# A change to a kernel

A Trainium2 kernel in raw Bass. Each change is traced through the code before it is run; then its result is given, and at the end why.

## The inputs

From the reference program:

~~~python
kernel_name = 'mk_gnn_ffn_d1_gnn_r8_944a0f'
~~~

The reference program's inputs, by name, type and shape:

~~~text
x: float32 [1250, 512]
src: int32 [40000]
dst: int32 [40000]
L0_gnn_W1: float32 [512, 256]
L0_gnn_b1: float32 [256]
L0_gnn_W2: float32 [256, 512]
L0_gnn_b2: float32 [512]
L0_ffn_W_gate: float32 [512, 8]
L0_ffn_b_gate: float32 [8]
L0_ffn_W_thr: float32 [512, 1]
L0_ffn_b_thr: float32 [1]
L0_ffn_W_exp: float32 [8, 512, 512]
L0_ffn_b_exp: float32 [8, 512]
~~~

## The kernel

This version passes the check below. Parts that the changes do not touch are left out, as marked.

~~~python
from contextlib import ExitStack
import concourse.bass as bass
from concourse import mybir
ALU = mybir.AluOpType
ACT = mybir.ActivationFunctionType
AX_X = mybir.AxisListType.X
F32 = mybir.dt.float32
F16 = mybir.dt.float16
I32 = mybir.dt.int32
I16 = mybir.dt.int16
ds = bass.ds
LN_EPS = 1e-5
MAX_THRESHOLD = 0.25
WSCALE = 64.0
def gnn_moe(nc, x, src, dst, W1, b1, W2, b2, Wg, bg, Wt, bt, We, be, out):
    N, D = x.shape
    C = W1.shape[1]
    NE = src.shape[0]
    EXP = We.shape[0]
    TILES = 10
    R = N // TILES
    KD = D // 128
    KC = C // 128
    EP = 125
    GJ = 4
    ROWS = NE // (EP * GJ)
    CH = ROWS * GJ
    WIN = 12
    HI = 10
    LO = 125
    SW = HI * LO
    POS = WIN * HI
    SEG = 126
    SEGS = 2
    HOT = SEGS * SEG
    REC = 2 * SEGS
    SHIFT = 128 - SEG
    NG = 54
    NV = 2 * NG
    CAP = 6
    RINGS = 5
    LAG = 5
    SUM_LAG = 7
    FIXED = ((1, 2, (6, 6)), (2, 1, (4, 4)))
    LOOP = ((1, (5, 5), 0), (2, (4, 4), 0), (3, (6,), 11), (4, (5,), 9), (5, (4,), 7), (10, (6,), 5), (13, (5,), 4),
            (30, (4,), 3), (NG - 1, (3,), 2), (NG, (2,), 0))
    FRONT = max(behind for g, parts, behind in LOOP)
    PADS = max(n * sum(parts) for g, n, parts in FIXED) + 2 * max(sum(parts) + behind for g, parts, behind in LOOP)
    CHUNKS = FRONT + CH + PADS
    WORD = 4096
    ROUND = 12582912.0
    G1 = EXP + 1
    BANK = 512
    assert R * TILES == N and SW == N and CH * EP == NE and LO == R and POS <= SEG and LO <= SEG
# ... lines 55 to 57 left out
    with ExitStack() as ctx:
        def sb(name, shape, dt=F32):
            return ctx.enter_context(nc.sbuf_tensor(name, shape, dt))
        def sem(name):
            return ctx.enter_context(nc.semaphore(name))
        ps_g = ctx.enter_context(nc.psum_tensor("ps_g", [128, 5 * BANK], F32))
        ps_w = [ctx.enter_context(nc.psum_tensor(f"ps_w{i}", [128, BANK], F32)) for i in range(2)]
        ps_a = ctx.enter_context(nc.psum_tensor("ps_a", [128, BANK], F32))
        g_view = ps_g[:, 0:KC * SW].rearrange("p (c s) -> p c s", c=KC)
        RING = 4
# ... lines 68 to 71 left out
        YS = len(ps_y)
        ps_first = ps_exp + [ps_w[0][0:R, :], ps_a[0:R, :], ps_w[1][0:R, :]]
        FIRST_AT = (0, 1, 2, 3, 4, 5, 6, 0, 1, 4)
        FILL_AT = TILES - RING
        PAIRS = TILES // 2
        UNITS = PAIRS * (EXP - 1)
        H = D // 2
        ps_y4 = [ps_g[:, 4 * BANK:5 * BANK], ps_g[:, 3 * BANK:4 * BANK], ps_a[:, :], ps_w[1][:, :]]
        ps_x3 = [ps_g[:, 2 * BANK:3 * BANK], ps_g[:, 0:BANK], ps_g[:, BANK:2 * BANK]]
        Y_AFTER = (1, 4, 6, 7)
        X_AFTER = (3, 8, 9)
        ps_spare = ps_w[0]
        BLOCKS = 7
# ... lines 85 to 89 left out
        TABLE = (NV - 4) * POS + SEG
        PIECE = 700
        PIECES = -(-TABLE // PIECE)
        PIECES_AHEAD = 5
# ... lines 94 to 103 left out
        ones = sb("ones", [128, 128])
# ... lines 105 to 108 left out
        b1_all = sb("b1_all", [R, C])
        b1_col = sb("b1_col", [128, KC])
        b1_wide = sb("b1_wide", [128, KC, R])
# ... lines 112 to 139 left out
        HOTS = 8
# ... lines 141 to 147 left out
        XTS = 4
# ... lines 149 to 152 left out
        counts = [sb(f"counts{i}", [128, 2 * LO]) for i in range(RINGS)]
        late = sb("late", [128, 4 * SW])
        a_t = [late[0:R, i * SW:(i + 1) * SW] for i in range(3)]
# ... lines 156 to 162 left out
        KB = 3 * EXP
# ... lines 164 to 170 left out
        W_GROUPS = ((0, 4), (4, 8), (8, TILES))
# ... lines 172 to 174 left out
        S_SLOTS = 3
# ... lines 176 to 207 left out
        w1_in, b1_in, w2_in, b2_in = sem("w1_in"), sem("b1_in"), sem("w2_in"), sem("b2_in")
# ... lines 209 to 220 left out
        r_scaled, b1_ready, b2_done, b2_ready = sem("r_scaled"), sem("b1_ready"), sem("b2_done"), sem("b2_ready")
# ... lines 222 to 225 left out
        win_done, win_out = sem("win_done"), sem("win_out")
        win_moved = [sem(f"win_moved{q}") for q in range(RINGS)]
        a_summed = sem("a_summed")
        g_done = sem("g_done")
# ... lines 230 to 245 left out
        mask_ready, be_hi_done, be_ready, bias_zeroed = sem("mask_ready"), sem("be_hi_done"), sem("be_ready"), sem("bias_zeroed")
        w_hi_done, w_3_ready, w_turned, w_t_ready, bias_done = (sem("w_hi_done"), sem("w_3_ready"), sem("w_turned"),
                                                                sem("w_t_ready"), sem("bias_done"))
        ln1_warm = sem("ln1_warm")
        CONSTS = 9
        SLOTS = TILES
        NORM_AT = {0: 2, 1: 4, 2: 5, 3: 6, 4: 7}
        RSTD_AT = {1: 0, 3: 1, 5: 2, 6: 3, 7: 4}
        MOMENTS_AHEAD = 4
        LAST_SLOT = {2: 0, 4: 1, 5: 2, 6: 3, 7: 4, 8: 5, 9: 6}
        turn_bank = [ps_g[:, (3 + k) * BANK:(4 + k) * BANK] for k in range(2)]
        r_bank = [ps_g[0:R, (1 + k) * BANK:(1 + k) * BANK + C] for k in range(2)]
        mean_bank = ps_g[:, 2 * BANK:2 * BANK + C]
        G_PARTS = ((0, 1), (1, 5), (5, TILES))
        SUMS_AT = {9: 0, 10: 1, 11: 2}
        tokens = [slice(i * R, (i + 1) * R) for i in range(TILES)]
        def windows_of(g):
            return (2 * g,) if g in (0, 1, NG - 1) else (2 * g, 2 * g + 1)
        def row_of(v):
            return WIN * (v // 2) if v < 4 else WIN * (v - 2)
        def fixed_of(g):
            return next(((n, tuple((0, m) for m in parts)) for end, n, parts in FIXED if g < end), (0, ()))
        def loop_of(g):
            parts = next(parts for end, parts, behind in LOOP if g < end)
            return tuple((s, m) for s in range(len(windows_of(g))) for m in parts)
        def size_of(parts):
            return sum(m for s, m in parts if s == 0)
        def stage_of(g):
            return g + sum(n for end, n, parts in FIXED if end <= g)
        def hot_at(stage, p):
            return 2 * (stage % 4) + p
        def group_rows(fill, *rows):
            a = 0
            for end, parts, behind in LOOP:
                n, ahead = sum(parts), fixed_of(a)[0] * size_of(fixed_of(a)[1])
                value_of = {"add_a": (n - 1) / 2.0 - CH - ahead, "add_b": (n - 1) / 2.0 - CH - ahead - behind, "first_b": float(behind),
                            "inv": 1.0 / n, "size": float(n * REC * WORD), "base": float((FRONT + CH + ahead) * REC * (WORD + 1))}
                for row, name in rows:
                    fill(row, value_of[name], a, end)
                a = end
        def behind_of(g):
            return next(behind for end, parts, behind in LOOP if g < end)
        def table_part(g):
            return -(-(row_of(windows_of(g)[-1]) * HI + SEG) // PIECE)
        MOVES, MOVED, MOVED_BY, LAST = [], [], {}, {}
# ... lines 291 to 299 left out
            MOVES.append(moves)
            total[g % RINGS] += 16 * len(moves)
            MOVED.append(total[g % RINGS])
            for s, a, z, tile, at in moves:
                LAST[tile] = g
                MOVED_BY[tile] = list(total)
        def moved(eng, tile):
            for q in range(RINGS):
                eng.wait_ge(win_moved[q], MOVED_BY[tile][q])
        PRODUCT, READ = {}, {}
        for t in range(UNITS + 1):
            for name, u in (("P1", t), ("P7", t - 1), ("P2", t), ("P3", t - 1), ("P6", t), ("P4", t - 1), ("P5", t)):
                if 0 <= u < UNITS:
# ... lines 313 to 316 left out
        def expert_of(u):
            return 1 + u // PAIRS
        block = ctx.enter_context(nc.Block())
        @block.sync
        def _(sp):
            sp.dma_start(dst_i[:, :, :], dst.rearrange("(g j e) -> g j e", j=GJ, e=EP)).then_inc(dst_in, 16)
            sp.dma_start(src_i[:, :, :], src.rearrange("(g j e) -> g j e", j=GJ, e=EP)).then_inc(src_in, 16)
            for j in range(TILES // 2):
                if j == 1:
                    sp.dma_start(w1_sb[:, :, :], W1.rearrange("(k p) c -> p k c", p=128)).then_inc(w1_in, 16)
                sp.dma_start(x_sb[0:112, 2 * j:2 * j + 2, :],
                             x[2 * j * R:(2 * j + 2) * R, :].rearrange("(t p) d -> p t d", p=R)[0:112, :, :]).then_inc(x_in[j], 16)
            sp.dma_start(b1_all[:, :], b1.partition_broadcast(R)).then_inc(b1_in, 16)
            sp.dma_start(b1_col[:, :], b1.rearrange("(c p) -> p c", p=128), allow_slow_non_contiguous=True).then_inc(b1_in, 16)
            def load_expert(e):
                sp.dma_start(stage[e % 2][:, :].rearrange("p (k f) -> p k f", k=KD),
                             We[e, :, :].rearrange("(k p) f -> p k f", p=128)).then_inc(we_in[e % 2], 16)
            sp.dma_start(w2_sb[:, :, :], W2.rearrange("(k p) c -> p k c", p=128)).then_inc(w2_in, 16)
            sp.dma_start(b2_sb[:, :], b2.partition_broadcast(R)).then_inc(b2_in, 16)
            sp.dma_start(wg_sb[:, :, 0:EXP], Wg.rearrange("(k p) c -> p k c", p=128)).then_inc(wg_in, 16)
            sp.dma_start(wg_sb[:, :, EXP:G1], Wt.rearrange("(k p) c -> p k c", p=128),
                         allow_slow_non_contiguous=True).then_inc(wg_in, 16)
            sp.dma_start(bg_sb[:, 0:EXP], bg.partition_broadcast(R)).then_inc(bg_in, 16)
            sp.dma_start(bg_sb[:, EXP:G1], bt.partition_broadcast(R)).then_inc(bg_in, 16)
            load_expert(0)
            load_expert(1)
            begun = 2
            for g in range(NG):
                q = g % RINGS
                sp.wait_ge(win_out, g + 1)
                for s, a, z, tile, at in MOVES[g]:
                    if tile > begun:
                        begun = tile
                        sp.wait_ge(g_done, tile - 2)
                        sp.wait_ge(a_summed, max(tile - 3, 1))
                    sp.dma_start(a_t[tile % 3][at:at + z - a, :].rearrange("p (h l) -> p h l", h=HI),
                                 counts[q][SHIFT + a * HI:SHIFT + z * HI, s * LO:(s + 1) * LO]).then_inc(win_moved[q], 16)
            sp.wait_ge(we_lo_done, 1)
            load_expert(2)
            sp.wait_ge(y_done, TILES)
            for r in range(3):
                sp.dma_start(be_in3[r * EXP:(r + 1) * EXP, :], be[:, :]).then_inc(be_in, 16)
            for e in range(3, EXP):
                sp.wait_ge(wb_lo_done, BLOCKS * (e - 2))
                load_expert(e)
            for u in range(UNITS - PAIRS, UNITS):
                for name, i in (("P3", 2 * (u % PAIRS)), ("P4", 2 * (u % PAIRS) + 1)):
                    sp.wait_ge(acc_step, READ[name, u])
                    sp.dma_start(out[i * R:i * R + 112, :], x_sb[0:112, i, :]).then_inc(out_sent, 16)
            sp.wait_ge(out_sent, 32 * TILES)
        @block.gpsimd
        def _(pool):
            nc.gpsimd.memset(ident[:, :], 0.0).then_inc(const_base, 1)
            nc.gpsimd.memset(ones[:, :], 1.0).then_inc(const_ready, 1)
            nc.gpsimd.memset(eps[:, :], LN_EPS).then_inc(const_ready, 1)
            nc.gpsimd.iota(base_row[:, 0:4], pattern=[[WIN, 2], [2 * N, 2]], base=0, channel_multiplier=0,
# ... lines 373 to 392 left out
            def fill(row, value, a, z):
                nc.gpsimd.memset(row[:, a:z], value).then_inc(rows_ready, 1)
# ... lines 395 to 402 left out
            def block_sums(e):
                w = stage[e % 2][:, :].rearrange("p (k f) -> p k f", k=KD)
                b11, b12, b21, b22 = w[:, 0:2, 0:H], w[:, 0:2, H:D], w[:, 2:4, 0:H], w[:, 2:4, H:D]
                pool.wait_ge(we_in[e % 2], 16 * (e // 2 + 1))
                pool.wait_ge(wb_lo_done, BLOCKS * (e - 1))
                nc.gpsimd.tensor_tensor(t_sum[:, T1 - T1, :, :], b12, b11, ALU.subtract).then_inc(t_added, 1)
                nc.gpsimd.tensor_tensor(t_sum[:, T3 - T1, :, :], b22, b12, ALU.subtract).then_inc(t_added, 1)
                pool.wait_ge(t_added, 4 * (e - 1) + 1)
                nc.gpsimd.tensor_tensor(t_sum[:, T2 - T1, :, :], b22, t_sum[:, T1 - T1, :, :], ALU.subtract).then_inc(t_added, 1)
                pool.wait_ge(t_added, 4 * (e - 1) + 3)
                nc.gpsimd.tensor_tensor(t_sum[:, T4 - T1, :, :], b21, t_sum[:, T2 - T1, :, :], ALU.subtract).then_inc(t_added, 1)
# ... lines 414 to 440 left out
        def _(act):
            def load_rest(k, a, z):
                act.dma_start(x_sb[112:R, a:z, :], x.rearrange("(t p) d -> p t d", p=R)[112:R, a:z, :]).then_inc(x_rest[k], 16)
            act.wait_ge(const_ready, 2)
            nc.scalar.activation(std1[:, 0:1], eps[0:R, :], ACT.Sqrt).then_inc(ln1_warm, 1)
            def moments(i):
                act.wait_ge(x_in[i // 2], 16)
                act.wait_ge(x_rest[min(i // 2, 1)], 16)
                nc.scalar.activation(moment_out[:, :], x_sb[:, i, :], ACT.Copy, scale=-1.0 / D,
                                     accum_out=minus_mean1[:, i:i + 1]).then_inc(ln1_mean, 1)
                act.wait_ge(ln1_mean, i + 1)
                nc.scalar.activation(moment_out[:, :], x_sb[:, i, :], ACT.Square, bias=minus_mean1[:, i:i + 1], scale=1.0,
                                     accum_out=squares1[:, i:i + 1]).then_inc(ln1_squares, 1)
                act.wait_ge(ln1_squares, i + 1)
                nc.scalar.activation(std1[:, i:i + 1], squares1[:, i:i + 1], ACT.Sqrt, bias=eps[0:R, :], scale=1.0 / D).then_inc(ln1_std, 1)
            def turned(i):
                act.wait_ge(x_turned, i + 1)
                if i >= XTS:
                    act.wait_ge(r_done, i - XTS + 1)
                nc.scalar.activation(x_t[i % XTS][:, :, :], turn_bank[i % 2].rearrange("p (k t) -> p k t", k=KD)[:, :, 0:R],
                                     ACT.Copy).then_inc(x_t_ready, 1)
            def rectified(i):
                act.wait_ge(r_done, i + 1)
                act.wait_ge(ln1_rstd, i // 2 + 1)
                nc.scalar.activation(r_sb[:, i, :], r_bank[i % 2], ACT.Copy, scale=rstd1[:, i:i + 1]).then_inc(r_scaled, 1)
            def block_out(g):
                q = g % RINGS
                if g >= RINGS:
                    act.wait_ge(win_moved[q], MOVED[g - RINGS])
                act.wait_ge(win_done, g + 1)
                cols = LO * len(windows_of(g))
                nc.scalar.activation(counts[q][:, 0:cols], ps_w[g % 2][:, 0:cols], ACT.Copy).then_inc(win_out, 1)
            def table(k):
                a, z = k * PIECE, min((k + 1) * PIECE, TABLE)
                nc.scalar.activation(places_all[:, a:z], places_all[:, 0:z - a], ACT.Identity, bias=piece_base[:, k:k + 1],
                                     scale=1.0).then_inc(places_ready, 1)
            load_rest(0, 0, 2)
            load_rest(1, 2, TILES)
            act.wait_ge(places_ready, 2)
            for k in range(1, 1 + PIECES_AHEAD):
                table(k)
            act.wait_ge(self_base, 2)
            act.wait_ge(const_ready, CONSTS)
            for a in (0, WIN):
                at = LO if a == 0 else 2 * LO + WIN
                nc.scalar.activation(self_lo[0:2 * WIN, at:at + WIN], ident[0:2 * WIN, a:a + WIN], ACT.Copy).then_inc(self_ready, 1)
            key_view = keys[:, FRONT * REC:(FRONT + CH) * REC].rearrange("p (c t) -> p c t", t=REC)
            act.wait_ge(keys_turned, 1)
            nc.scalar.activation(key_view[:, :, 0:2], ps_w[0][0:EP, 0:CH].unsqueeze(2).broadcast_to([EP, CH, 2]),
                                 ACT.Copy).then_inc(keys_placed, 1)
            act.wait_ge(keys_turned, 2)
            nc.scalar.activation(key_view[:, :, 2:REC], ps_w[1][0:EP, 0:CH].unsqueeze(2).broadcast_to([EP, CH, 2]),
                                 ACT.Copy).then_inc(keys_placed, 1)
            turned(0)
            turned(1)
            for i in range(MOMENTS_AHEAD):
                moments(i)
            turned(2)
            turned(3)
            for k in range(SLOTS):
                if k + MOMENTS_AHEAD < TILES:
                    moments(k + MOMENTS_AHEAD)
                if k > 0:
                    rectified(k - 1)
                if k + XTS < TILES:
                    turned(k + XTS)
                if k in LAST_SLOT:
                    block_out(LAST_SLOT[k])
            rectified(TILES - 1)
            act.wait_ge(b1_in, 32)
            nc.scalar.activation(b1_all[:, :], b1_all[:, :], ACT.Copy, scale=-1.0).then_inc(b1_ready, 1)
            for c in range(KC):
                nc.scalar.activation(b1_wide[:, c, :], ones[:, 0:R], ACT.Copy, scale=b1_col[:, c:c + 1]).then_inc(b1_ready, 1)
            def high_blocks(e, n):
                w = stage[e % 2][:, :].rearrange("p (k f) -> p k f", k=KD)
                hi = wb_hi[e % 2]
                if n == 0:
                    act.wait_ge(we_in[e % 2], 16 * (e // 2 + 1))
                    if e == 2:
                        act.wait_ge(exp_done, TILES)
                    if e > 2:
                        act.wait_ge(product_done, PRODUCT["P4", PAIRS * (e - 2) - 1])
                    nc.scalar.activation(hi[:, B11, :, :], w[:, 0:2, 0:H], ACT.Copy, scale=WSCALE).then_inc(wb_hi_done, 1)
                if n == 1:
                    nc.scalar.activation(hi[:, B21:B22 + 1, :, :].rearrange("p q k f -> p k q f"),
                                         w[:, 2:4, :].rearrange("p k (q f) -> p k q f", q=2), ACT.Copy, scale=WSCALE).then_inc(wb_hi_done, 1)
                if n == 2:
                    act.wait_ge(t_added, 4 * e)
                    nc.scalar.activation(hi[:, T1:T4 + 1, :, :], t_sum[:, :, :, :], ACT.Copy, scale=WSCALE).then_inc(wb_hi_done, 1)
            for g in range(max(LAST_SLOT.values()) + 1, NG):
                block_out(g)
                if PIECES_AHEAD + g - max(LAST_SLOT.values()) < PIECES:
                    table(PIECES_AHEAD + g - max(LAST_SLOT.values()))
                if g in (38, 40, 42):
                    high_blocks(1, (g - 38) // 2)
                if g == 33:
                    act.wait_ge(we_in[0], 16)
                    nc.scalar.activation(we_hi, stage[0][:, :], ACT.Copy, scale=WSCALE).then_inc(we_hi_done, 1)
                if g == 35:
                    act.wait_ge(wg_in, 32)
                    nc.scalar.activation(wg_2[:, :, 0:G1], wg_sb[:, :, :], ACT.Copy, scale=WSCALE).then_inc(wg_hi_done, 1)
            act.wait_ge(g_done, TILES)
            for a, z in G_PARTS:
                nc.scalar.activation(g_sb[:, :, a * R:z * R], g_view[:, :, a * R:z * R], ACT.Copy).then_inc(g_out, 1)
            def deviation(i):
                act.wait_ge(ln2_mv, i + 1)
                nc.scalar.activation(std2[:, i:i + 1], mv2[:, i, 1:2], ACT.Sqrt, bias=eps[0:R, :], scale=1.0).then_inc(ln2_std, 1)
            def norm(i):
                act.wait_ge(ln2_shift, i + 1)
                if i >= 2:
                    act.wait_ge(xn2_turned, i - 1)
                nc.scalar.activation(xn[i % 2][:, :], x_sb[:, i, :], ACT.Identity, bias=shift2[:, i:i + 1],
                                     scale=rstd2[:, i:i + 1]).then_inc(xn2_ready, 1)
            def turn(i):
                act.wait_ge(xn2_turned, i + 1)
                turned_x = ps_t[i % 2][:, :].rearrange("p (k t) -> p k t", k=KD)[:, :, 0:R]
                nc.scalar.activation(xt[:, :, tokens[i]], turned_x, ACT.Copy).then_inc(xt_ready, 1)
                nc.scalar.activation(xhi[:, :, tokens[i]], turned_x, ACT.Copy).then_inc(xhi_ready, 1)
            def high_sums(j):
                act.wait_ge(s_pads, 1 + S_SLOTS)
                act.wait_ge(s_added, 4 * (j + 1))
                nc.scalar.activation(s_hi[:, j, :, :, :], s_sum[j % S_SLOTS], ACT.Copy).then_inc(s_hi_done, 1)
# ... lines 563 to 597 left out
        def _(dve):
            def fill(row, value, a, z):
                nc.vector.memset(row[:, a:z], value).then_inc(rows_ready, 1)
# ... lines 601 to 661 left out
            def rstd(j):
                dve.wait_ge(ln1_std, 2 * j + 2)
                nc.vector.reciprocal(rstd1[:, 2 * j:2 * j + 2], std1[:, 2 * j:2 * j + 2]).then_inc(ln1_rstd, 1)
            def centre():
                dve.wait_ge(w1_mean, 1)
                nc.vector.scalar_tensor_tensor(out=w1_sb[:, :, :], in0=mean_bank.unsqueeze(1).broadcast_to([128, KD, C]),
                                               scalar=-1.0 / D, in1=w1_sb[:, :, :], op0=ALU.mult, op1=ALU.add).then_inc(w1_ready, 1)
            def first_norm(n):
                if n == 0:
                    centre()
                if n in RSTD_AT:
                    rstd(RSTD_AT[n])
            def places_of(v, n):
                base = places_all[0:EP, 0:SEG]
                return bass.AP(base.tensor, base.offset, [list(base.ap[0]), [0, n], [row_of(v) * HI, SEGS], [2, SEG // 2], [1, 2]])
            def compare(g):
                word = dve.snap(word_reg)
                dve.wait_ge(places_ready, 1 + table_part(g))
                if g == 0:
                    dve.wait_ge(pads_ready, 2)
                windows = windows_of(g)
                def one_step(stage, parts, k, ahead):
                    for p, (s, n) in enumerate(parts):
                        key_at = nc.s_assert_within(
                            k + (s * behind_of(g) + sum(m for r, m in parts[:p] if r == s) - ahead) * REC, 0, (CHUNKS - n) * REC,
                            skip_runtime_bounds_check_because="the table's steps begin at or behind a group's first chunk, the pads hold the rest")
                        if p == 0:
                            dve.wait_ge(hot_used, dve.snap(need_reg))
                        nc.vector.tensor_tensor(hot[hot_at(stage, p)][:, 0:n, :].rearrange("p c (k x j) -> p c k x j", k=SEGS, j=2),
                                                places_of(windows[s], n),
                                                keys[:, ds(key_at, n * REC)].rearrange("p (c k j) -> p c k j", k=SEGS, j=2).unsqueeze(3)
                                                .broadcast_to([EP, n, SEGS, SEG // 2, 2]),
                                                ALU.is_equal).then_inc(hot_ready[p], 1)
                def step_done():
                    dve.reg_add(turn_reg, turn_reg, 1)
                    dve.reg_add(need_reg, turn_reg, 1)
                stage = stage_of(g)
                steps, parts = fixed_of(g)
                for f in range(steps, 0, -1):
                    dve.reg_add(need_reg, end_reg[stage % 4], 1)
                    one_step(stage, parts, word % WORD, f * size_of(parts))
                    step_done()
                    dve.reg_mov(end_reg[stage % 4], turn_reg)
                    stage = stage + 1
                    first_norm(NORM_AT[g] - f)
                parts = loop_of(g)
                step = size_of(parts) * REC
                dve.reg_add(need_reg, end_reg[stage % 4], 1)
                with dve.Fori(word % WORD, word // WORD, step) as k:
                    one_step(stage, parts, k, 0)
                    if g + 1 < NG:
                        dve.reg_load(word_reg, wtab[0:1, g + 1:g + 2])
                    step_done()
                dve.reg_mov(end_reg[stage % 4], turn_reg)
            def column_sum(i):
                moved(dve, i)
                if i > 1:
                    dve.wait_ge(a_summed, i - 1)
                nc.vector.tensor_tensor(a_sum, a_t[0] if i == 1 else a_sum, a_t[i % 3], ALU.add).then_inc(a_summed, 1)
            def block_sum(q):
                w = stage[1][:, :].rearrange("p (k f) -> p k f", k=KD)
                b11, b12, b21, b22 = w[:, 0:2, 0:H], w[:, 0:2, H:D], w[:, 2:4, 0:H], w[:, 2:4, H:D]
                if q == T1:
                    dve.wait_ge(we_in[1], 16)
                    nc.vector.tensor_tensor(t_sum[:, T1 - T1, :, :], b12, b11, ALU.subtract).then_inc(t_added, 1)
                if q == T3:
                    nc.vector.tensor_tensor(t_sum[:, T3 - T1, :, :], b22, b12, ALU.subtract).then_inc(t_added, 1)
                if q == T2:
                    dve.wait_ge(t_added, 1)
                    nc.vector.tensor_tensor(t_sum[:, T2 - T1, :, :], b22, t_sum[:, T1 - T1, :, :], ALU.subtract).then_inc(t_added, 1)
                if q == T4:
                    dve.wait_ge(t_added, 3)
                    nc.vector.tensor_tensor(t_sum[:, T4 - T1, :, :], b21, t_sum[:, T2 - T1, :, :], ALU.subtract).then_inc(t_added, 1)
            def raise_to_bias(half):
                a, z = half * TILES // 2, (half + 1) * TILES // 2
                dve.wait_ge(b1_ready, 1 + KC)
                dve.wait_ge(r_scaled, TILES)
                nc.vector.tensor_tensor(r_sb[:, a:z, :], r_sb[:, a:z, :], b1_all[:, :].unsqueeze(1).broadcast_to([R, z - a, C]),
                                        ALU.max).then_inc(r_ready, 1)
            RAISE_AT = {10: 0, 13: 1}
            SUM_AT = {5: T1, 6: T3, 7: T2, 8: T4}
            COLUMNS_AT = {LAST[i] + SUM_LAG: i for i in range(1, TILES - 2)}
            for g in range(NG):
                compare(g)
                if g in NORM_AT:
                    first_norm(NORM_AT[g])
                if g in SUM_AT:
                    block_sum(SUM_AT[g])
                if g in RAISE_AT:
                    raise_to_bias(RAISE_AT[g])
                if g in COLUMNS_AT:
                    column_sum(COLUMNS_AT[g])
# ... lines 754 to 760 left out
            def low_block(e, q):
                w = stage[e % 2][:, :].rearrange("p (k f) -> p k f", k=KD)
                of = {B11: w[:, 0:2, 0:H], B21: w[:, 2:4, 0:H], B22: w[:, 2:4, H:D]}
                dve.wait_ge(wb_hi_done, 3 * (e - 1) + (1 if q == B11 else 2 if q <= B22 else 3))
                nc.vector.scalar_tensor_tensor(out=wb_lo[e % 2][:, q, :, :], in0=of[q] if q <= B22 else t_sum[:, q - T1, :, :],
                                               scalar=WSCALE, in1=wb_hi[e % 2][:, q, :, :],
                                               op0=ALU.mult, op1=ALU.subtract).then_inc(wb_lo_done, 1)
# ... lines 768 to 807 left out
            def low_sums(j):
                dve.wait_ge(s_hi_done, j + 1)
                nc.vector.tensor_tensor(s_lo[:, j, :, :, :], s_sum[j % S_SLOTS], s_hi[:, j, :, :, :],
                                        ALU.subtract).then_inc(s_lo_done, 1)
            s = [0]
            def step(ins):
                ins.then_inc(gate_step, 1)
                s[0] = s[0] + 1
                dve.wait_ge(gate_step, s[0])
            def per_tile(col):
                return col[:, :].unsqueeze(2).broadcast_to([R, TILES, EXP])
# ... lines 819 to 850 left out
            def add_first(i):
                dve.wait_ge(exp_done, i + 1)
                nc.vector.scalar_tensor_tensor(out=x_sb[:, i, :], in0=ps_first[FIRST_AT[i]], scalar=weight_s[:, 0, i:i + 1],
                                               in1=x_sb[:, i, :], op0=ALU.mult, op1=ALU.add).then_inc(acc_step, 1)
            def add_bias(i):
                dve.wait_ge(bias_done, i + 1)
                nc.vector.tensor_tensor(x_sb[:, i, :], ps_spare[0:R, :], x_sb[:, i, :], ALU.add).then_inc(bias_added, 1)
            def add_product(name, u, bank, i, a, z, at):
                dve.wait_ge(product_done, PRODUCT[name, u])
                dve.wait_ge(acc_step, READ[name, u] - 2)
                nc.vector.scalar_tensor_tensor(out=x_sb[:, i, a:z], in0=bank[0:R, at:at + z - a],
                                               scalar=weight_s[:, expert_of(u), i:i + 1], in1=x_sb[:, i, a:z],
                                               op0=ALU.mult, op1=ALU.add).then_inc(acc_step, 1)
# ... lines 864 to 918 left out
        def _(pe):
# ... lines 920 to 932 left out
            def turn_x(i):
                if i % 2 == 0:
                    pe.wait_ge(x_in[i // 2], 16)
                if i in (0, 2):
                    pe.wait_ge(x_rest[i // 2], 16)
                if i >= 2:
                    pe.wait_ge(x_t_ready, i - 1)
                for k in range(KD):
                    t = nc.tensor.transpose(turn_bank[i % 2][:, k * 128:k * 128 + R], x_sb[:, i, k * 128:(k + 1) * 128], ident[0:R, 0:R])
                t.then_inc(x_turned, 1)
# ... lines 943 to 955 left out
            def hidden(i):
                if i == 0:
                    pe.wait_ge(w1_ready, 1)
                if i >= 2:
                    pe.wait_ge(r_scaled, i - 1)
                pe.wait_ge(x_t_ready, i + 1)
                for k in range(KD):
                    z = nc.tensor.matmul(r_bank[i % 2], x_t[i % XTS][:, k, :], w1_sb[:, k, :], start=(k == 0), stop=(k == KD - 1))
                z.then_inc(r_done, 1)
            cuts = [(c, max(c * SW, k * BANK), min((c + 1) * SW, (k + 1) * BANK))
                    for c in range(KC) for k in range(5) if max(c * SW, k * BANK) < min((c + 1) * SW, (k + 1) * BANK)]
            def aggregate(i, first, last, closes=None):
                if first == 0:
                    moved(pe, i)
                    if i == 0:
                        pe.wait_ge(r_scaled, TILES)
                    pe.wait_ge(r_ready, 1 if i < TILES // 2 else 2)
                for n, (c, a, z) in enumerate(cuts[first:last]):
                    opens = i == 0 and (first + n == 0 or a // BANK != cuts[first + n - 1][1] // BANK)
                    g = nc.tensor.matmul(ps_g[:, a:z], r_sb[:, i, c * 128:(c + 1) * 128], a_t[i % 3][:, a - c * SW:z - c * SW],
                                         start=opens, stop=False, skip_group_check=True)
                    if n == 0 and closes is not None:
                        g.then_inc(win_done, 1)
                if last == len(cuts):
                    g.then_inc(g_done, 1)
            turn_reg = pe.alloc_register("pe_turn")
            pe.reg_mov(turn_reg, 1)
            slot = [0]
            def next_slot():
                k = slot[0]
                if k == 0:
                    turn_x(2)
                    turn_x(3)
                if k < SLOTS:
                    hidden(k)
                    if k + XTS < TILES:
                        turn_x(k + XTS)
                slot[0] = k + 1
            def self_entries(g):
                bank = ps_w[g % 2]
                cols = LO * len(windows_of(g))
                row = row_of(2 * g)
                tile, at = row // R, row % R
                last = min(row + WIN * len(windows_of(g)), N)
                whole = last <= (tile + 1) * R
                rows = 128 if whole else (tile + 1) * R - row
                nc.tensor.matmul(bank[:, 0:cols], self_pos[0:rows, HI - 1 - tile:HI - 1 - tile + 128],
                                 self_lo[0:rows, LO - at:LO - at + cols], start=True, stop=False, skip_group_check=True)
                if not whole:
                    a = 0 if rows <= WIN else LO
                    nc.tensor.matmul(bank[:, a:cols], self_pos[:, HI - 2 - tile:HI - 2 - tile + 128],
                                     self_lo[:, 2 * LO - at + a:2 * LO - at + cols], start=False, stop=False, skip_group_check=True)
            def count(g):
                bank = ps_w[g % 2]
                if g >= 2:
                    pe.wait_ge(win_out, g - 1)
                self_entries(g)
                def one_step(stage, parts):
                    turn = pe.snap(turn_reg)
                    for p, (s, n) in enumerate(parts):
                        one_hots = hot[hot_at(stage, p)]
                        pe.wait_ge(hot_ready[p], turn)
                        for c in range(n):
                            mm = nc.tensor.matmul(bank[:, s * LO:(s + 1) * LO], one_hots[:, c, HOT - 128:HOT], one_hots[:, c, 0:LO],
                                                  start=False, stop=False, skip_group_check=True)
                    mm.then_inc(hot_used, 1)
                    pe.reg_add(turn_reg, turn_reg, 1)
                stage = stage_of(g)
                steps, parts = fixed_of(g)
                for f in range(steps):
                    one_step(stage, parts)
                    stage = stage + 1
                    next_slot()
                with pe.Fori(0, pe.value_load(wtab[0:1, NG + g:NG + g + 1])):
                    one_step(stage, loop_of(g))
            pe.wait_ge(self_ready, 4)
            begins = [LAST[i] + LAG for i in range(TILES)]
            pieces = {}
            for i in range(TILES - 1):
                for n in range(len(cuts)):
                    pieces.setdefault(begins[i] + min(n, 4), []).append((i, n))
            for g in range(NG):
                count(g)
                if g not in pieces:
                    nc.tensor.matmul(ps_w[g % 2][:, 0:2], zeros[0:1, 0:128], zeros[0:1, 0:2], start=False, stop=True,
                                     skip_group_check=True).then_inc(win_done, 1)
                    next_slot()
                else:
                    i, n = pieces[g][0]
                    aggregate(i, n, n + len(pieces[g]), closes=g)
            for g in sorted(pieces):
                if g >= NG:
                    aggregate(TILES - 2, pieces[g][0][1], pieces[g][-1][1] + 1)
            aggregate(TILES - 1, 0, 2)
            pe.wait_ge(w2_in, 16)
            pe.wait_ge(b1_ready, 1 + KC)
            pe.wait_ge(win_out, NG)
            for c in range(KC):
                b = nc.tensor.matmul(ps_w[1][0:R, :], b1_wide[:, c, :], w2_sb[:, c, :], start=(c == 0), stop=(c == KC - 1))
            b.then_inc(b2_done, 1)
            pe.wait_ge(a_summed, TILES - 1)
            for i in range(TILES):
                dg = nc.tensor.matmul(ps_a[0:R, i:i + 1], a_sum[:, i * R:(i + 1) * R], ones[0:R, 0:1], start=True, stop=True)
            dg.then_inc(deg_done, 1)
            aggregate(TILES - 1, 2, len(cuts))
            def y_tile(i):
                pe.wait_ge(g_out, 1 + sum(i >= z for a, z in G_PARTS))
                if i >= YS:
                    pe.wait_ge(x1_ready, i - YS + 1)
                elif i >= 1:
                    pe.wait_ge(g_out, len(G_PARTS))
                for c in range(KC):
                    y = nc.tensor.matmul(ps_y[i % YS], g_sb[:, c, tokens[i]], w2_sb[:, c, :], start=(c == 0), stop=(c == KC - 1))
                y.then_inc(y_done, 1)
            def turn(i):
                pe.wait_ge(xn2_ready, i + 1)
                if i == 1:
                    pe.wait_ge(b2_ready, 1)
                if i > 1:
                    pe.wait_ge(xhi_ready, i - 1)
                if i == 0:
                    pe.wait_ge(deg_ready, 1)
                for k in range(KD):
                    t = nc.tensor.transpose(ps_t[i % 2][:, k * 128:k * 128 + R], xn[i % 2][:, k * 128:(k + 1) * 128], ident[0:R, 0:R])
                t.then_inc(xn2_turned, 1)
            def gate(i):
                pe.wait_ge(xlo_ready, i + 1)
                if i == 0:
                    pe.wait_ge(wg_lo_done, 1)
                    pe.wait_ge(g_out, len(G_PARTS))
                for k in range(KD):
                    nc.tensor.matmul(ps_gate[:, i, :], xhi[:, k, tokens[i]], wg_2[:, k, :], start=(k == 0), stop=False,
                                     skip_group_check=True)
                for k in range(KD):
                    gt = nc.tensor.matmul(ps_gate[:, i, 0:G1], xlo[:, k, tokens[i]], wg_2[:, k, 0:G1], start=False,
                                          stop=(k == KD - 1), skip_group_check=True)
                gt.then_inc(gate_done, 1)
# ... lines 1093 to 1124 left out
            def tile_of(i, k):
                at = k * N + i * R
                return split[:, at:at + 128], split[:, KD * N + at:KD * N + at + 128]
            def sum_of(j, c, k):
                return s_hi[:, j, c, k, :], s_lo[:, j, c, k, :]
            def product(u, halves, q, out_cols, opens):
                par = expert_of(u) % 2
                for k, (hi_x, lo_x) in enumerate(halves):
                    nc.tensor.matmul(out_cols, hi_x, wb_hi[par][:, q, k, :], start=(opens and k == 0), stop=False, skip_group_check=True)
                    nc.tensor.matmul(out_cols, hi_x, wb_lo[par][:, q, k, :], start=False, stop=False, skip_group_check=True)
                    mm = nc.tensor.matmul(out_cols, lo_x, wb_hi[par][:, q, k, :], start=False, stop=(k == 1), skip_group_check=True)
                mm.then_inc(product_done, 1)
            def turn_weights(g):
                a, z = W_GROUPS[g]
                if g == 0:
                    pe.wait_ge(w_3_ready, 2)
                    pe.wait_ge(acc_step, TILES)
                else:
                    pe.wait_ge(w_t_ready, g)
                for i in range(a, z):
                    t = nc.tensor.transpose(ps_spare[0:KB, (i - a) * R:(i - a + 1) * R], w_3[:, i, :], ident[0:R, 0:R])
                t.then_inc(w_turned, 1)
            def bias_tile(i):
                if i == 0:
                    pe.wait_ge(w_t_ready, len(W_GROUPS))
                    pe.wait_ge(be_ready, 1)
                else:
                    pe.wait_ge(bias_added, i)
                nc.tensor.matmul(ps_spare[0:R, :], w_t[:, tokens[i]], be_3[:, :], start=True, stop=True).then_inc(bias_done, 1)
# ... lines 1154 to 1192 left out
_INS = ['x', 'src', 'dst', 'L0_gnn_W1', 'L0_gnn_b1', 'L0_gnn_W2', 'L0_gnn_b2', 'L0_ffn_W_gate', 'L0_ffn_b_gate',
        'L0_ffn_W_thr', 'L0_ffn_b_thr', 'L0_ffn_W_exp', 'L0_ffn_b_exp']
_OUTS = [((1250, 512), 'float32')]
def kernel(**inputs):
# ... lines 1197 to 1202 left out
    for name in _INS:
        a = _np.ascontiguousarray(inputs[name])
        arrays[f"in_{name}_dram"] = a
        args.append(nc.dram_tensor(f"in_{name}_dram", a.shape, _mybir.dt.from_np(a.dtype), kind="ExternalInput").ap())
    for i, (shape, dtype) in enumerate(_OUTS):
        dt = _mybir.dt.from_np(_np.dtype(dtype))
        args.append(nc.dram_tensor(f"out_{i}_dram", shape, dt, kind="ExternalOutput").ap())
# ... lines 1210 to 1214 left out
~~~

## The check

Each version is built for the chip and then run in the instruction-level simulator with its race detector on. The run must end, and the outputs must be finite and agree with the reference within bounds. A version can fail by a data race, a semaphore race, a deadlock, NaN or inf, wrong values, a read of memory that it has not written, or a refusal by the build. The simulator fills memory that was never written with NaN and refuses most reads of bytes that still belong to an earlier tile.

## Change 1, to the kernel above

~~~diff
--- before.py
+++ after.py
@@ -41,11 +41,11 @@
     RINGS = 5
     LAG = 5
     SUM_LAG = 7
-    FIXED = ((1, 2, (6, 6)), (2, 1, (4, 4)))
+    FIXED = ((1, 2, (6, 6)), (2, 1, (4, 4)), (3, 1, (6,)), (4, 1, (5,)), (5, 1, (4,)))
     LOOP = ((1, (5, 5), 0), (2, (4, 4), 0), (3, (6,), 11), (4, (5,), 9), (5, (4,), 7), (10, (6,), 5), (13, (5,), 4),
             (30, (4,), 3), (NG - 1, (3,), 2), (NG, (2,), 0))
     FRONT = max(behind for g, parts, behind in LOOP)
-    PADS = max(n * sum(parts) for g, n, parts in FIXED) + 2 * max(sum(parts) + behind for g, parts, behind in LOOP)
+    PADS = max(n * sum(parts) for end, n, parts in FIXED) + 2 * max(sum(parts) + behind for g, parts, behind in LOOP)
     CHUNKS = FRONT + CH + PADS
     WORD = 4096
     ROUND = 12582912.0
@@ -249,10 +249,11 @@
         ln1_warm = sem("ln1_warm")
         CONSTS = 9
         SLOTS = TILES
-        NORM_AT = {0: 2, 1: 4, 2: 5, 3: 6, 4: 7}
-        RSTD_AT = {1: 0, 3: 1, 5: 2, 6: 3, 7: 4}
+        SLOT_STEPS = 2
+        SLOTTED = 13
+        RSTD_AT = {1: 0, 4: 1, 8: 2, 12: 3, 16: 4}
         MOMENTS_AHEAD = 4
-        LAST_SLOT = {2: 0, 4: 1, 5: 2, 6: 3, 7: 4, 8: 5, 9: 6}
+        ACT_MOVES = 14
         turn_bank = [ps_g[:, (3 + k) * BANK:(4 + k) * BANK] for k in range(2)]
         r_bank = [ps_g[0:R, (1 + k) * BANK:(1 + k) * BANK + C] for k in range(2)]
         mean_bank = ps_g[:, 2 * BANK:2 * BANK + C]
@@ -264,7 +265,8 @@
         def row_of(v):
             return WIN * (v // 2) if v < 4 else WIN * (v - 2)
         def fixed_of(g):
-            return next(((n, tuple((0, m) for m in parts)) for end, n, parts in FIXED if g < end), (0, ()))
+            n, parts = next(((n, parts) for end, n, parts in FIXED if g < end), (0, ()))
+            return n, tuple((s, m) for s in range(len(windows_of(g))) for m in parts)
         def loop_of(g):
             parts = next(parts for end, parts, behind in LOOP if g < end)
             return tuple((s, m) for s in range(len(windows_of(g))) for m in parts)
@@ -272,6 +274,8 @@
             return sum(m for s, m in parts if s == 0)
         def stage_of(g):
             return g + sum(n for end, n, parts in FIXED if end <= g)
+        def last_step_of(g):
+            return g + sum(n for end, n, parts in FIXED if end <= g + 1)
         def hot_at(stage, p):
             return 2 * (stage % 4) + p
         def group_rows(fill, *rows):
@@ -303,6 +307,16 @@
             for s, a, z, tile, at in moves:
                 LAST[tile] = g
                 MOVED_BY[tile] = list(total)
+        def move(eng, g, strip, begun):
+            q = g % RINGS
+            for s, a, z, tile, at in MOVES[g]:
+                if s == strip:
+                    if tile > begun[0]:
+                        begun[0] = tile
+                        eng.wait_ge(g_done, tile - 2)
+                        eng.wait_ge(a_summed, max(tile - 3, 1))
+                    eng.dma_start(a_t[tile % 3][at:at + z - a, :].rearrange("p (h l) -> p h l", h=HI),
+                                  counts[q][SHIFT + a * HI:SHIFT + z * HI, s * LO:(s + 1) * LO]).then_inc(win_moved[q], 16)
         def moved(eng, tile):
             for q in range(RINGS):
                 eng.wait_ge(win_moved[q], MOVED_BY[tile][q])
@@ -340,17 +354,12 @@
             sp.dma_start(bg_sb[:, EXP:G1], bt.partition_broadcast(R)).then_inc(bg_in, 16)
             load_expert(0)
             load_expert(1)
-            begun = 2
+            begun = [2]
             for g in range(NG):
-                q = g % RINGS
                 sp.wait_ge(win_out, g + 1)
-                for s, a, z, tile, at in MOVES[g]:
-                    if tile > begun:
-                        begun = tile
-                        sp.wait_ge(g_done, tile - 2)
-                        sp.wait_ge(a_summed, max(tile - 3, 1))
-                    sp.dma_start(a_t[tile % 3][at:at + z - a, :].rearrange("p (h l) -> p h l", h=HI),
-                                 counts[q][SHIFT + a * HI:SHIFT + z * HI, s * LO:(s + 1) * LO]).then_inc(win_moved[q], 16)
+                move(sp, g, 0, begun)
+                if g < ACT_MOVES:
+                    move(sp, g, 1, begun)
             sp.wait_ge(we_lo_done, 1)
             load_expert(2)
             sp.wait_ge(y_done, TILES)
@@ -497,15 +506,19 @@
                 moments(i)
             turned(2)
             turned(3)
+            ended = {last_step_of(g): g for g in range(SLOTTED)}
             for k in range(SLOTS):
                 if k + MOMENTS_AHEAD < TILES:
                     moments(k + MOMENTS_AHEAD)
+                else:
+                    table(1 + PIECES_AHEAD + k + MOMENTS_AHEAD - TILES)
                 if k > 0:
                     rectified(k - 1)
-                if k + XTS < TILES:
-                    turned(k + XTS)
-                if k in LAST_SLOT:
-                    block_out(LAST_SLOT[k])
+                for step in range(SLOT_STEPS * k, SLOT_STEPS * (k + 1)):
+                    if step in ended:
+                        block_out(ended[step])
+                    if step == SLOT_STEPS * k and k + XTS < TILES:
+                        turned(k + XTS)
             rectified(TILES - 1)
             act.wait_ge(b1_in, 32)
             nc.scalar.activation(b1_all[:, :], b1_all[:, :], ACT.Copy, scale=-1.0).then_inc(b1_ready, 1)
@@ -527,10 +540,15 @@
                 if n == 2:
                     act.wait_ge(t_added, 4 * e)
                     nc.scalar.activation(hi[:, T1:T4 + 1, :, :], t_sum[:, :, :, :], ACT.Copy, scale=WSCALE).then_inc(wb_hi_done, 1)
-            for g in range(max(LAST_SLOT.values()) + 1, NG):
+            begun = [2]
+            first_out = 1 + max(g for g in range(SLOTTED) if last_step_of(g) < SLOT_STEPS * SLOTS)
+            for g in range(first_out, NG):
                 block_out(g)
-                if PIECES_AHEAD + g - max(LAST_SLOT.values()) < PIECES:
-                    table(PIECES_AHEAD + g - max(LAST_SLOT.values()))
+                if g >= ACT_MOVES:
+                    act.wait_ge(win_out, g + 1)
+                    move(act, g, 1, begun)
+                if 1 + PIECES_AHEAD + MOMENTS_AHEAD + g - first_out < PIECES:
+                    table(1 + PIECES_AHEAD + MOMENTS_AHEAD + g - first_out)
                 if g in (38, 40, 42):
                     high_blocks(1, (g - 38) // 2)
                 if g == 33:
@@ -703,7 +721,7 @@
                     step_done()
                     dve.reg_mov(end_reg[stage % 4], turn_reg)
                     stage = stage + 1
-                    first_norm(NORM_AT[g] - f)
+                    first_norm(last_step_of(g) - f)
                 parts = loop_of(g)
                 step = size_of(parts) * REC
                 dve.reg_add(need_reg, end_reg[stage % 4], 1)
@@ -735,16 +753,15 @@
             def raise_to_bias(half):
                 a, z = half * TILES // 2, (half + 1) * TILES // 2
                 dve.wait_ge(b1_ready, 1 + KC)
-                dve.wait_ge(r_scaled, TILES)
+                dve.wait_ge(r_scaled, z)
                 nc.vector.tensor_tensor(r_sb[:, a:z, :], r_sb[:, a:z, :], b1_all[:, :].unsqueeze(1).broadcast_to([R, z - a, C]),
                                         ALU.max).then_inc(r_ready, 1)
-            RAISE_AT = {10: 0, 13: 1}
+            RAISE_AT = {11: 0, 17: 1}
             SUM_AT = {5: T1, 6: T3, 7: T2, 8: T4}
             COLUMNS_AT = {LAST[i] + SUM_LAG: i for i in range(1, TILES - 2)}
             for g in range(NG):
                 compare(g)
-                if g in NORM_AT:
-                    first_norm(NORM_AT[g])
+                first_norm(last_step_of(g))
                 if g in SUM_AT:
                     block_sum(SUM_AT[g])
                 if g in RAISE_AT:
@@ -980,17 +997,15 @@
                     g.then_inc(g_done, 1)
             turn_reg = pe.alloc_register("pe_turn")
             pe.reg_mov(turn_reg, 1)
-            slot = [0]
-            def next_slot():
-                k = slot[0]
-                if k == 0:
-                    turn_x(2)
-                    turn_x(3)
-                if k < SLOTS:
+            def slot_behind(step):
+                k = step // SLOT_STEPS
+                if k * SLOT_STEPS == step and k < SLOTS:
+                    if k == 0:
+                        turn_x(2)
+                        turn_x(3)
                     hidden(k)
                     if k + XTS < TILES:
                         turn_x(k + XTS)
-                slot[0] = k + 1
             def self_entries(g):
                 bank = ps_w[g % 2]
                 cols = LO * len(windows_of(g))
@@ -1025,21 +1040,26 @@
                 for f in range(steps):
                     one_step(stage, parts)
                     stage = stage + 1
-                    next_slot()
+                    slot_behind(last_step_of(g) - steps + f)
                 with pe.Fori(0, pe.value_load(wtab[0:1, NG + g:NG + g + 1])):
                     one_step(stage, loop_of(g))
             pe.wait_ge(self_ready, 4)
-            begins = [LAST[i] + LAG for i in range(TILES)]
             pieces = {}
             for i in range(TILES - 1):
                 for n in range(len(cuts)):
-                    pieces.setdefault(begins[i] + min(n, 4), []).append((i, n))
+                    g = LAST[i] + LAG + min(n, 4)
+                    if i == 0:
+                        g = SLOTTED + n // 3
+                    if i == 1:
+                        g = SLOTTED + 2 + n // 2
+                    pieces.setdefault(g, []).append((i, n))
+            assert last_step_of(SLOTTED - 1) >= SLOT_STEPS * (SLOTS - 1)
             for g in range(NG):
                 count(g)
                 if g not in pieces:
                     nc.tensor.matmul(ps_w[g % 2][:, 0:2], zeros[0:1, 0:128], zeros[0:1, 0:2], start=False, stop=True,
                                      skip_group_check=True).then_inc(win_done, 1)
-                    next_slot()
+                    slot_behind(last_step_of(g))
                 else:
                     i, n = pieces[g][0]
                     aggregate(i, n, n + len(pieces[g]), closes=g)
~~~

### Trace

1. The hunks, in diff order.
 - FIXED gains one fixed step for groups 2, 3 and 4. The PADS variable is only renamed.
 - NORM_AT and LAST_SLOT give way to SLOT_STEPS=2, SLOTTED=13, a new RSTD_AT and ACT_MOVES=14.
 - fixed_of now covers both strips. `last_step_of` and `move` are new.
 - SP moves strip 0 always and strip 1 only for g<14. ACT moves strip 1 from g=14 (counts, a_t, win_moved).
 - The ACT slot loop follows steps. Calls `table(6..9)` go into slots 6..9, and later tables are renumbered.
 - DVE: first_norm goes by step, raise_to_bias waits `r_scaled, z`, and RAISE_AT becomes {11: 0, 17: 1}.
 - PE: `slot_behind` replaces `next_slot`, and the pieces of tiles 0 and 1 start at 13 and 15.

2. Step numbers. `last_step_of(g)` adds every n whose end <= g+1. g=0 gives 2, g=1 gives 4, g=2 gives 6, g=3 gives 8, g=4 gives 10, g=5 gives 11, g=11 gives 17 and g=12 gives 18. The assert compares 18 >= 18 and holds. `first_out` is 1+12 = 13. `ended` covers g=0..12, all below step 20, so block_out runs once per group.

3. Fixed steps. Groups 2..4 have two parts (s=0 and s=1), hot_at uses p=0,1, and sizes are at most 6, as group 0 already uses. stage_of(3) = 3+4 = 7, which follows group 2's stages 5 and 6. group_rows subtracts `ahead` = 6, 5, 4 from both the start and the base, so the fixed step reads at k-ahead from a position at or above FRONT's floor. The n*sum maximum stays 12. No overrun shows.

4. Table pieces. TABLE = 104*120+126 = 12606, so PIECES = 19. ACT makes 1..5 early, 6..9 in slots 6..9, and 10..18 at g=13..21 (10+g-13 < 19). Compare(18) needs table_part = ceil(4326/700) = 7, thus piece 6, made in slot 6. Each piece is made exactly once and early enough.

5. Do the two move queues break win_moved? For g=16 on ring 1, SP and ACT each add 16 per DMA. Waiters use MOVED (whole-group totals) or MOVED_BY (`list(total)` after a whole group). The ring's next group starts only behind `act.wait_ge(win_moved[q], MOVED[g - RINGS])`. The wait is for everything issued so far, so no partial count can satisfy it.

6. Does ACT stall for ever inside `move`? Tile 3 starts at row 375, in strip 1 of group 16 (rows 372..383). ACT waits g_done >= 1 and a_summed >= 1. There are six cuts with KC=2 (512, 512, 226, 286, 512, 452 columns). Tile 0 takes groups 13 and 14, so g_done 1 comes at 14. column_sum(1) is at 11+7 = 18. DVE reaches it if PE runs count(18), which waits win_out >= 17, given by block_out(16), which precedes the move. That clears. Tile 5 at group 27 needs g_done 3 (group 25) and a_summed 2 (group 23). Tile 9 at group 47 needs g_done 7 (group 46) and a_summed 6 (group 44). Both clear.

7. a_t overwrites. Each queue keeps its own `begun` and waits before its first write of a tile above 2: tile 3 into a_t[0] is behind PE's tile 0 and DVE's column_sum(1). Tile 2 uses a fresh buffer. These orders hold.

8. rstd. ln1_std 2 is needed at step 1, and ACT gives it before its slots. ln1_std 10 is needed at step 16, and moments(9) runs in ACT slot 5, which ends with steps 10 and 11. rectified(8) in slot 9 needs ln1_rstd 5 from step 16 (group 10). No cycle there.

9. The moved raise. Can DVE pass raise_to_bias(0) after compare(11)? It waits `dve.wait_ge(b1_ready, 1 + KC)`, that is 3, then `r_scaled, 5`. The increments of b1_ready are one on b1_all and KC on b1_wide. All three sit on ACT after `rectified(TILES - 1)`, and that opens with `act.wait_ge(r_done, i + 1)`, here 10.

10. Who gives r_done 10? `hidden(9)` on PE. `slot_behind(step)` calls hidden(k) when step = 2k, so hidden(9) comes at step 18, which is `last_step_of(12)`. For a group without a fixed step, that call stands after `count(12)`. ACT also reaches `block_out(12)` in slot 9, needing win_done 13, also after count(12).

11. What does count(12) need? Its loop runs `pe.wait_ge(hot_ready[p], turn)`, with increments from compare(12) on DVE. DVE issues compare(12) only after the g=11 body, which ends in raise_to_bias(0). The cycle is:
 - DVE waits b1_ready for ACT.
 - ACT waits win_done 13 (then r_done 10) for PE.
 - PE waits hot_ready for DVE's compare(12).

12. Could group 12's loop have zero trips, letting PE through? In compare, `dve.reg_load(word_reg, wtab[0:1, g + 1:g + 2])` stands inside the Fori body. The next group's word is loaded only if the loop runs, so the design takes at least one trip in every group. Group 12 therefore waits for a one-hot.

13. Could b1_ready rise elsewhere? The wait constant 1+KC equals exactly the printed increments, and the b1_wide matmul on PE uses the same count. Before the change, ten slots were spent by group 6 (three at g=0, two at g=1, one each for 2..6), so a raise at 10 lay well behind hidden(9). Now hidden(9) lies at group 12 and the raise at 11. The relaxed `r_scaled, z` helps only the second wait; b1_ready still follows all ten tiles on ACT.

14. Weighing. Slots, tables, split moves and a_t reuse close. The wait cycle at DVE group 11 is fixed by program order on three in-order queues and does not depend on timing. It comes before aggregate(0) at 13 and before any ACT move at 14. The omitted gate_weights, token_sums and turn_over are not on this path. The forecast is a hang: DVE at b1_ready >= 3, ACT in slot 9, PE in count(12).

Verdict before the run: it deadlocks (chance of passing: 3 in 100).

### Result

The version deadlocked.

~~~text
DeadlockException: Deadlock detected!
simulate(): machine quiescent with 38 timeline(s) still parked — deadlock:
  core 0 I-107: parked on SemWait { wait: SyncWait { sync_type: semaphore, id: 153, ant_name: Some("win_out"), wait_mode: sem_ge_imm, wait_value: Some(13), wait_reg: None }, receive_overhead_ns: 0 }
  core 0 I-1627: parked on SemWait { wait: SyncWait { sync_type: semaphore, id: 142, ant_name: Some("b1_ready"), wait_mode: sem_ge_imm, wait_value: Some(3), wait_reg: None }, receive_overhead_ns: 11 }
  core 0 I-302: parked on SemWait { wait: SyncWait { sync_type: semaphore, id: 153, ant_name: Some("win_out"), wait_mode: sem_ge_imm, wait_value: Some(54), wait_reg: None }, receive_overhead_ns: 35 }
[cut]
~~~

## Trying a fix

Step 11 found it: `b1_ready` at 3 is DVE's wait in `raise_to_bias(0)`. `win_out` at 13 is SP's wait for group 12; `win_out` at 54 is likely a left-out wait. The raise must follow `compare(12)`, which releases `hidden(9)`, yet precede tile 0's aggregation at group 13.

~~~diff
--- before.py
+++ after.py
@@ -757,5 +757,5 @@
                 nc.vector.tensor_tensor(r_sb[:, a:z, :], r_sb[:, a:z, :], b1_all[:, :].unsqueeze(1).broadcast_to([R, z - a, C]),
                                         ALU.max).then_inc(r_ready, 1)
-            RAISE_AT = {11: 0, 17: 1}
+            RAISE_AT = {12: 0, 17: 1}
             SUM_AT = {5: T1, 6: T3, 7: T2, 8: T4}
             COLUMNS_AT = {LAST[i] + SUM_LAG: i for i in range(1, TILES - 2)}
~~~

With the raise at 12, compare(12) is already issued, so PE finishes count(12) and runs hidden(9), and ACT drains group 12, rectifies tile 9 and raises b1_ready to 3. DVE's last `first_norm` reciprocal stands at step 16, group 10, so nothing ACT needs to raise b1_ready to 3 is behind the raise. PE needs r_ready first after count(13). The remaining risk is a hidden race in the split moves or in left-out lines. Chance of passing: 86 in 100.

The patched version passed the check.

The run confirms that the cycle is gone and no other fault shows in the check; the patched version was not run on a chip. The patch cures the fault but leaves `dve.wait_ge(r_scaled, z)` idle for the first half, as `b1_ready` follows all ten tiles. "The raise must follow `compare(12)`" is true only while the bias copies stay there: ACT could make them earlier. `win_out` 54 was a guess at left-out lines.

## Why change 1 failed

The rule comes from the code: engines that each issue in order hang when every one waits for an increment that stands behind another's wait. In the passing kernel hidden(9) came at group 6 and the first raise at group 10, so ACT could reach the bias work. A chip would hang too, since the Trainium skill's page on debugging hangs names unsatisfiable semaphore waits as a cause (not run).

The trace in hindsight. Steps 9 to 11 decided it, and they hold.

Step 3 is false in "The n*sum maximum stays 12": FIXED's first entry is 2 steps of (6, 6), so the maximum is 2 * 12 = 24, before and after the change. Step 3 is also false in "subtracts `ahead` = 6, 5, 4 from both the start and the base": `add_a` and `add_b` subtract `ahead`, but `base` adds it, as `(FRONT + CH + ahead)`. Step 3's claim that the reads stay above the floor was not worked out.

Step 12 inferred at least one trip from where `reg_load` stands, because the filling of `wtab` is not printed; the deadlock supports it for group 12. The patched version keeps the split moves, the renumbered tables and the new fixed steps, so the closings of steps 4 to 8 stand in the checker.

To carry over. When a change delays work on one engine's queue or moves a consumer between groups, find where each awaited increment stands on its producer's queue, and check that nothing ahead of it there needs a group the waiting engine has yet to issue.
